# A change to a kernel

A Trainium2 kernel in Tile. Each change is traced through the code before it is run; then its result is given, and at the end why.

## The inputs

From the reference program:

~~~python
kernel_name = 'mk_conv_seq_d2_conv_nchw512_64207e'
def setup_inputs(seed: int = 0):
    np.random.seed(seed)
    _w = jnp.asarray
    def _rec_inputs():
        import jax
        import jax.numpy as jnp
        _gk = jax.random.key(seed)
        x = -0.0002928 + 1 * jax.random.normal(jax.random.fold_in(_gk, 1), (8, 512, 32, 32), jnp.float32)
        return x
    x = _rec_inputs()
    def _L0_conv_setup():
        import jax, jax.numpy as jnp
        import numpy as np
        GROUPS = 8
        N_HEADS = 8
        EPS = 1e-05
        key = jax.random.key(seed)
        ks = jax.random.split(key, 3)
        B, C, H, W = (8, 512, 32, 32)
        x = jax.random.normal(ks[0], (B, C, H, W), dtype=jnp.float32)
        qkv_w = jax.random.normal(ks[1], (3 * C, C), dtype=jnp.float32) * (1.0 / np.sqrt(C))
        proj_w = jax.random.normal(ks[2], (C, C), dtype=jnp.float32) * (1.0 / np.sqrt(C))
        return {'x': x, 'norm_gamma': jnp.ones((C,), jnp.float32), 'norm_beta': jnp.zeros((C,), jnp.float32), 'qkv_w': qkv_w, 'qkv_b': jnp.zeros((3 * C,), jnp.float32), 'proj_w': proj_w, 'proj_b': jnp.zeros((C,), jnp.float32)}
    _L0_conv_all = _L0_conv_setup()
    _L0_conv_in = {k: v for k, v in _L0_conv_all.items() if k in ('norm_gamma', 'norm_beta', 'qkv_w', 'qkv_b', 'proj_w', 'proj_b', )}
    del _L0_conv_all
    def _L1_conv_setup():
        import jax, jax.numpy as jnp
        import numpy as np
        EPS = 1e-05
        GROUPS = 8
        NUM_HEADS = 8
        def _group_norm(x, w, b):
            B, C, H, W = x.shape
            xg = x.reshape(B, GROUPS, -1)
            mean = xg.mean(axis=-1, keepdims=True)
            var = xg.var(axis=-1, keepdims=True)
            xn = ((xg - mean) * jax.lax.rsqrt(var + EPS)).reshape(B, C, H, W)
            return xn * w[None, :, None, None] + b[None, :, None, None]
        key = jax.random.key(seed)
        ks = jax.random.split(key, 6)
        C = 512
        s = 1.0 / np.sqrt(C)
        return {'x': jax.random.normal(ks[0], (8, C, 32, 32), dtype=jnp.float32), 'gn_w': jnp.ones((C,), jnp.float32), 'gn_b': jnp.zeros((C,), jnp.float32), 'wq': jax.random.normal(ks[1], (C, C), jnp.float32) * s, 'bq': jnp.zeros((C,), jnp.float32), 'wk': jax.random.normal(ks[2], (C, C), jnp.float32) * s, 'bk': jnp.zeros((C,), jnp.float32), 'wv': jax.random.normal(ks[3], (C, C), jnp.float32) * s, 'bv': jnp.zeros((C,), jnp.float32), 'wp': jax.random.normal(ks[4], (C, C), jnp.float32) * s, 'bp': jnp.zeros((C,), jnp.float32)}
    _L1_conv_all = _L1_conv_setup()
    _L1_conv_in = {k: v for k, v in _L1_conv_all.items() if k in ('gn_w', 'gn_b', 'wq', 'bq', 'wk', 'bk', 'wv', 'bv', 'wp', 'bp', )}
    del _L1_conv_all
    return {
        "x": x,
        "L0_conv_norm_gamma": _L0_conv_in["norm_gamma"],
        "L0_conv_norm_beta": _L0_conv_in["norm_beta"],
        "L0_conv_qkv_w": _L0_conv_in["qkv_w"],
        "L0_conv_qkv_b": _L0_conv_in["qkv_b"],
        "L0_conv_proj_w": _L0_conv_in["proj_w"],
        "L0_conv_proj_b": _L0_conv_in["proj_b"],
        "L1_conv_gn_w": _L1_conv_in["gn_w"],
        "L1_conv_gn_b": _L1_conv_in["gn_b"],
        "L1_conv_wq": _L1_conv_in["wq"],
        "L1_conv_bq": _L1_conv_in["bq"],
        "L1_conv_wk": _L1_conv_in["wk"],
        "L1_conv_bk": _L1_conv_in["bk"],
        "L1_conv_wv": _L1_conv_in["wv"],
        "L1_conv_bv": _L1_conv_in["bv"],
        "L1_conv_wp": _L1_conv_in["wp"],
        "L1_conv_bp": _L1_conv_in["bp"],
    }
~~~

## The kernel

This version passes the check below. Parts that the changes do not touch are left out, as marked.

~~~python
from collections import deque
from contextlib import ExitStack
import concourse.bass as bass
import concourse.tile as tile
from concourse import mybir
from concourse._compat import with_exitstack
from concourse.masks import make_identity
F32 = mybir.dt.float32
I32 = mybir.dt.int32
AF = mybir.ActivationFunctionType
ALU = mybir.AluOpType
AX = mybir.AxisListType
ET = mybir.EngineType
PSUM = bass.MemoryType.PSUM
DRAM = bass.MemoryType.DRAM
P = 128
B, C, H, W = 8, 512, 32, 32
S = H * W
NH = 8
HD = C // NH
GROUPS = 8
EPS = 1e-5
SCALE = HD ** -0.5
NC = C // P
NT = S // P
HALF = S // 2
HP = NH // 2
NVEC = 6 * NC
GAMMA, BETA, BQ, BK, BP, BV = (i * NC for i in range(6))
SUM_LIMIT = 1e10
LEAD = 2
RP = 32
NQ = P // RP
CH = C // 2
A11, A12, A22, S1, S2, S3, S4 = range(7)
NW = 7
K, V, Q, O = range(4)
FACTOR = {1: A11, 2: A12, 3: S4, 4: A22, 5: S1, 6: S2, 7: S3}
ORDER = (1, 5, 6, 2, 7, 3, 4)
OUTER = (1, 2, 6, 5, 7, 3, 4)
QT = HALF // 2
RING = 8
class Env:
    def vec(self, layer, which, cc):
        at = layer * NVEC + which + cc
        return self.vec_sb[:, at : at + 1]
def make_constants(nc, const, env, vecs):
    env.vec_sb = const.tile([P, 2 * NVEC], F32, name="vec_sb")
    nc.sync.dma_start(env.vec_sb, vecs)
    gsize = C // GROUPS
    env.blk = const.tile([P, P], F32, name="blk")
    nc.gpsimd.memset(env.blk, 0.0)
    for g in range(P // gsize):
        sl = slice(g * gsize, (g + 1) * gsize)
        nc.gpsimd.memset(env.blk[sl, sl], 1.0 / gsize)
    env.neg_half = const.tile([P, NC], F32, name="neg_half")
    nc.gpsimd.memset(env.neg_half, -0.5)
@with_exitstack
def fast_path(
    ctx: ExitStack, tc: tile.TileContext, env: Env, x: bass.AP, wqkv: list, wp: list,
    out: bass.AP,
):
    nc = tc.nc
    xpool = ctx.enter_context(tc.tile_pool(name="xpool", bufs=2))
    acts = ctx.enter_context(tc.tile_pool(name="acts", bufs=1))
    epool = ctx.enter_context(tc.tile_pool(name="epool", bufs=LEAD + 2))
    apool = ctx.enter_context(tc.tile_pool(name="apool", bufs=2))
    small = ctx.enter_context(tc.tile_pool(name="small", bufs=2))
    dram = ctx.enter_context(tc.tile_pool(name="dram", bufs=2, space=DRAM))
    ring = ctx.enter_context(tc.tile_pool(name="ring", bufs=RING))
    wdram = ctx.enter_context(tc.tile_pool(name="wdram", bufs=1, space=DRAM))
    ps, turns = {}, [0]
    out_bias = acts.tile([P, 2, NC], F32, name="out_bias")
    bias_step = acts.tile([P, 2, 2, 2], F32, name="bias_step")
    lmax = acts.tile([RP, RP], F32, name="lmax")
    nc.gpsimd.memset(lmax, 1.0)
    rmax = acts.tile([RP, RP], F32, name="rmax")
    nc.gpsimd.memset(rmax, 1.0)
    jobs = [(b0 + i, layer) for b0 in range(0, B, 2) for layer in range(2) for i in range(2)]
    xs = {}
    todo = []
    clock = [0.0]
    def later(delay, fn):
        todo.append((clock[0] + delay, fn))
    def advance(us):
        clock[0] += us
        due = [t for t in todo if t[0] <= clock[0]]
        for t in due:
            todo.remove(t)
            t[1]()
    def banks(half, use):
        if half in ps:
            ps.pop(half)[0].__exit__(None, None, None)
        turns[0] += 1
        guard = tc.tile_pool(
            name=f"ps{half}_{turns[0]}", bufs=2 if use == "two" else 1, space=PSUM,
            side=("left", "right")[half], reuse_waits="tile",
        )
        ps[half] = (guard, guard.__enter__())
    def two_banks(tag, name):
        return ps[0 if tag == "sc" else 1][1].tile([P, 2, HALF], F32, tag=tag, name=name)
    def bank(half, tag, name):
        return ps[half][1].tile([P, HALF], F32, tag=tag, name=name)
    def raw_block(layer, which, i, j):
        if which == O:
            w, at = wp[layer], 0
        else:
            w, at = wqkv[layer], {Q: 0, K: C, V: 2 * C}[which]
        cols = slice(at + i * CH, at + (i + 1) * CH)
        return w[j * CH : (j + 1) * CH, cols].rearrange("(cc p) o -> p cc o", p=P)
    factors, deep = {}, {}
    def load_blocks(w, layer, which):
        for at, i, j in ((A11, 0, 0), (A12, 0, 1), (A22, 1, 1), (S3, 1, 0)):
            nc.sync.dma_start(w[:, at], raw_block(layer, which, i, j))
    def factor(w, part):
        if part == 0:
            nc.vector.tensor_add(w[:, S1], w[:, S3], w[:, A22])
        elif part == 1:
            nc.vector.tensor_sub(w[:, S2], w[:, S1], w[:, A11])
        elif part == 2:
            nc.vector.tensor_sub(w[:, S3], w[:, A11], w[:, S3])
        else:
            nc.vector.tensor_sub(w[:, S4], w[:, A12], w[:, S2])
    def store_factors(w, layer, which):
        keep = wdram.tile([P, NW, 2, CH], F32, name=f"keep_{which}_{layer}")
        nc.sync.dma_start(keep, w)
        factors[which, layer] = keep
    plan, held, raw = deque(), {}, set()
    def fetch():
        if not plan:
            return
        key = plan.popleft()
        n, which, o = key
        layer = jobs[n][1]
        w = ring.tile([P, NW, P], F32, tag="w", name=f"w_{which}_{n}_{o}")
        held[key] = w
        src = factors[which, layer][:, FACTOR[o]]
        if which in (V, O):
            nc.sync.dma_start(wide(w), src)
        elif (which, layer, o) in deep:
            nc.sync.dma_start(w, deep[which, layer, o])
        else:
            for at, i, j in ((A11, 0, 0), (A12, 0, 1), (A22, 1, 1), (S3, 1, 0)):
                nc.sync.dma_start(w[:, at], src[:, j, i * P : (i + 1) * P])
            raw.add(key)
    def prepare(key):
        if key not in raw:
            return
        raw.discard(key)
        n, which, o = key
        w = held[key]
        for part in range(4):
            factor(w, part)
        keep = wdram.tile([P, NW, P], F32, name=f"deep_{which}_{jobs[n][1]}_{o}")
        deep[which, jobs[n][1], o] = keep
        later(1.0, lambda: nc.sync.dma_start(keep, w))
    def used(key):
        del held[key]
        later(2.5, fetch)
    def wide(w):
        return w.rearrange("p a b -> p (a b)")[:, : 2 * CH].rearrange("p (cc o) -> p cc o", cc=2)
    def load_x(b):
        xs[b] = xpool.tile([P, NC, S], F32, tag="x", name=f"x_{b}")
        for cc in range(NC):
            nc.sync.dma_start(xs[b][:, cc, :], x[b, cc * P : (cc + 1) * P, :])
    def norm_steps(n, alone=False):
        b, layer = jobs[n]
        xt = xs[b]
        stats = small.tile([P, NC, 2, 6], F32, tag="stats", name=f"stats_{n}")
        mv = small.tile([P, NC, 2], F32, tag="mv", name=f"mv_{n}")
        dev = small.tile([P, NC], F32, tag="dev", name=f"dev_{n}")
        mean = small.tile([P, NC], F32, tag="mean", name=f"mean_{n}")
        var = small.tile([P, NC], F32, tag="var", name=f"var_{n}")
        mul = small.tile([P, NC], F32, tag="mul", name=f"mul_{n}")
        g0 = layer * NVEC + GAMMA
        def stat(cc):
            for sh in range(2):
                nc.vector.bn_stats(stats[:, cc, sh, :], xt[:, cc, sh * HALF : (sh + 1) * HALF])
            nc.vector.bn_aggr(mv[:, cc, :], stats[:, cc, :, :].rearrange("p s k -> p (s k)"))
        def group_mean(src, name):
            if alone:
                pm = bank(0, "z", name)
                nc.tensor.matmul(pm[:, :NC], env.blk, src, start=True, stop=True)
                return [(slice(0, P), pm[:, :NC])]
            pm = two_banks("sc", name)
            for h in range(2):
                r = slice(h * HD, (h + 1) * HD)
                nc.tensor.matmul(pm[r, h, :NC], env.blk[r, r], src[r], start=True, stop=True)
            return [(slice(h * HD, (h + 1) * HD), pm[h * HD : (h + 1) * HD, h, :NC]) for h in range(2)]
        def first():
            for r, pm in group_mean(mv[:, :, 0], f"pm_{n}"):
                nc.vector.tensor_copy(mean[r], pm)
            nc.vector.tensor_sub(dev, mv[:, :, 0], mean)
            nc.vector.tensor_mul(dev, dev, dev)
            nc.vector.tensor_add(dev, dev, mv[:, :, 1])
        def second():
            for r, pv in group_mean(dev, f"pvar_{n}"):
                nc.vector.tensor_scalar(var[r], pv, EPS, None, ALU.add)
            nc.gpsimd.tensor_tensor(var, var, env.neg_half, ALU.pow)
        def scale(cc):
            if cc == 0:
                nc.vector.tensor_mul(mul, var, env.vec_sb[:, g0 : g0 + NC])
                xn[0] = acts.tile([P, NC, S], F32, tag="xn", name=f"xn_{n}")
            nc.vector.tensor_scalar(
                xn[0][:, cc, :], xt[:, cc, :], mean[:, cc : cc + 1], mul[:, cc : cc + 1],
                ALU.subtract, ALU.mult,
            )
        def shift(cc):
            nc.scalar.activation(
                xn[0][:, cc, :], xn[0][:, cc, :], AF.Identity, bias=env.vec(layer, BETA, cc)
            )
        reads = [lambda cc=cc: stat(cc) for cc in range(NC)]
        steps = [first, second]
        for cc in range(NC + 1):
            def both(cc=cc):
                if cc > 0:
                    shift(cc - 1)
                if cc < NC:
                    scale(cc)
            steps.append(both)
        return reads, steps
    xn, tx, to = [None], [None], [None]
    qt, kt, vt = [None], [None], [None]
    def combine(src, t, part):
        b11, b12 = src[:, 0:2, :HALF], src[:, 0:2, HALF:]
        b21, b22 = src[:, 2:4, :HALF], src[:, 2:4, HALF:]
        if part == 0:
            nc.vector.tensor_sub(t[:, 0], b12, b11)
        elif part == 1:
            nc.vector.tensor_sub(t[:, 1], b22, t[:, 0])
        elif part == 2:
            nc.vector.tensor_sub(b12, b22, b12)
        else:
            nc.vector.tensor_sub(t[:, 2], b21, t[:, 1])
    def right(src, t, o):
        if o in (4, 5, 6):
            return t[:, {5: 0, 6: 1, 4: 2}[o]]
        rows = 0 if o in (1, 7) else 2
        cols = slice(0, HALF) if o in (1, 2) else slice(HALF, S)
        return src[:, rows : rows + 2, cols]
    def inner_sums(part, direct):
        if direct:
            d = deep_x[0]
            r = xn[0].rearrange("p (j a) (t b e) -> p j a t b e", a=2, t=2, b=2)
            def blk(a, b):
                return r[:, :, a, :, b, :]
            def at(c):
                return d[:, c].rearrange("p (j t) e -> p j t e", j=2)
        else:
            d = deep_t[0]
            r = tx[0].rearrange("p k a (b e) -> p k a b e", b=2)
            def blk(a, b):
                return r[:, :, a, b, :]
            def at(c):
                return d[:, c]
        if part == 0:
            nc.vector.tensor_sub(at(0), blk(0, 1), blk(0, 0))
        elif part == 1:
            nc.vector.tensor_sub(at(1), blk(1, 1), at(0))
        elif part == 2:
            nc.vector.tensor_sub(at(2), blk(1, 1), blk(0, 1))
        else:
            nc.vector.tensor_sub(at(3), blk(1, 0), at(1))
    def chain(product, put5, put, z, y, u, w):
        def step(o):
            product(o, {1: z, 5: w, 6: z, 2: y, 7: z, 3: u, 4: z}[o], o in (1, 5))
            if o == 1:
                nc.scalar.copy(y, z)
            elif o == 5:
                put5(w)
            elif o == 6:
                nc.scalar.copy(u, z)
            elif o == 2:
                put(0, 0, y)
            elif o == 7:
                put(1, 1, z)
            elif o == 3:
                put(0, 1, u)
            else:
                put(1, 0, z)
        return step
    def half_phase(n, which, src, t, group, order):
        steps = []
        for i in range(2):
            z, y, u, w = (bank(i, b, f"{b}_{which}_{n}_{i}") for b in "zyuv")
            steps.append(chain(*group(i), z, y, u, w))
        thunks = []
        for o in order:
            key = (n, which, o)
            thunks.append(lambda o=o: (steps[0](o), advance(1.72)))
            def second(o=o, key=key):
                steps[1](o)
                if key in held:
                    used(key)
                advance(1.72)
            thunks.append(second)
        return thunks
    def v_phase(n, order, first=None):
        vt[0] = acts.tile([P, NT, C], F32, tag="v", name=f"v_{n}")
        dst, src = vt[0], xn[0]
        def group(i):
            s5 = epool.tile([P, 2, HALF], F32, tag="e", name=f"s5_{n}_{i}")[:, 0, :]
            def product(o, ps, start):
                w = first[:, FACTOR[o]] if first is not None else wide(held[n, V, o])
                r = right(src, tx[0], o)
                for ti in range(2):
                    t0 = (2 * i + ti) * P
                    for cc in range(2):
                        nc.tensor.matmul(
                            ps[:, ti * CH : (ti + 1) * CH], r[:, cc, t0 : t0 + P], w[:, cc, :],
                            start=(start and ti == 0 and cc == 0), stop=(cc == 1),
                            skip_group_check=True,
                        )
            def tokens(ps):
                return ps.rearrange("p (t c) -> p t c", t=2)
            def put(oh, sh, ps):
                t0 = sh * NT // 2 + 2 * i
                to_ = dst[:, t0 : t0 + 2, oh * CH : (oh + 1) * CH]
                if sh == 0:
                    nc.scalar.copy(to_, tokens(ps))
                else:
                    nc.vector.tensor_add(to_, tokens(ps), tokens(s5))
            return product, lambda ps: nc.scalar.copy(s5, ps), put
        return half_phase(n, V, src, tx, group, order)
    def proj_phase(n):
        b, layer = jobs[n]
        xt, src = xs[b], qt[0]
        def group(i):
            s5 = epool.tile([P, 2, HALF], F32, tag="e", name=f"s5o_{n}_{i}")
            def at(oh, sh):
                return xt[:, 2 * oh + i, sh * HALF : (sh + 1) * HALF]
            def product(o, ps, start):
                w = wide(held[n, O, o])
                r = right(src, to[0], o)
                for cc in range(2):
                    nc.tensor.matmul(
                        ps, w[:, cc, i * P : (i + 1) * P], r[:, cc, :],
                        start=(start and cc == 0), stop=(cc == 1), skip_group_check=True,
                    )
            def put5(ps):
                for oh in range(2):
                    nc.vector.tensor_add(s5[:, oh, :], ps, at(oh, 1))
            def put(oh, sh, ps):
                oc = 2 * oh + i
                more = s5[:, oh, :] if sh == 1 else at(oh, 0)
                nc.vector.scalar_tensor_tensor(
                    at(oh, sh), ps, out_bias[:, layer, oc : oc + 1], more, ALU.add, ALU.add
                )
                if layer == 1:
                    cols = slice(sh * HALF, (sh + 1) * HALF)
                    nc.sync.dma_start(out[b, oc * P : (oc + 1) * P, cols], at(oh, sh))
            return product, put5, put
        return half_phase(n, O, src, to, group, ORDER)
    def deep_phases(n):
        layer = jobs[n][1]
        dst = {}
        chains = [(K, o) for o in OUTER] + [(Q, o) for o in OUTER]
        tiles = {}
        def begin(c):
            which, o = chains[c]
            if o == OUTER[0]:
                name = "k" if which == K else "q"
                dst[which] = acts.tile([P, NC, S], F32, tag=name, name=f"{name}_{n}")
                (kt if which == K else qt)[0] = dst[which]
            if c + 2 < len(chains):
                prepare((n,) + chains[c + 2])
            e = epool.tile([P, 2, HALF], F32, tag="e", name=f"p_{n}_{c}")
            tiles[which, o] = e
            s5 = small.tile([P, QT], F32, tag="s5", name=f"s5_{n}_{c}", bufs=3)
            half = c % 2
            z, y, u, w = (
                bank(half, b, f"{b}d_{n}_{c}")[:, :QT] for b in ("vyuz", "zyuv")[(c // 2) % 2]
            )
            r = right(xn[0], tx[0], o)
            if o in (4, 5, 6):
                sums = deep_t[0][:, :, {5: 0, 6: 1, 4: 2}[o], :]
            else:
                at = {1: 0, 7: 1, 2: 2, 3: 3}[o]
                sums = deep_x[0][:, :, at, :]
            moving = {
                1: r[:, 0, :QT], 2: r[:, 1, :QT], 3: r[:, 1, QT:],
                5: sums[:, 0, :], 6: sums[:, 1, :], 7: sums[:, 2, :], 4: sums[:, 3, :],
            }
            lhs = held[n, which, o]
            def bias(oo):
                if o in (1, 6, 7):
                    return None
                if o == 3:
                    return bias_step[:, layer, int(which == Q), oo : oo + 1]
                oc = oo if o == 2 else 2 + oo
                return env.vec(layer, BK if which == K else BQ, oc)
            def product(i, ps, start):
                nc.tensor.matmul(
                    ps, lhs[:, FACTOR[i], :], moving[i], start=start, stop=True,
                    skip_group_check=True,
                )
            def put(oo, ph, ps):
                to_ = e[:, oo, ph * QT : (ph + 1) * QT]
                b = bias(oo)
                if ph == 0:
                    if b is None:
                        nc.scalar.copy(to_, ps)
                    else:
                        nc.scalar.activation(to_, ps, AF.Identity, bias=b)
                elif b is None:
                    nc.vector.tensor_add(to_, ps, s5)
                else:
                    nc.vector.scalar_tensor_tensor(to_, ps, b, s5, ALU.add, ALU.add)
            return chain(product, lambda ps: nc.scalar.copy(s5, ps), put, z, y, u, w)
        def end(c):
            which, o = chains[c]
            used((n, which, o))
            d = dst[which]
            def quarter(oh, sh):
                return d[:, 2 * oh : 2 * oh + 2, sh * HALF : (sh + 1) * HALF]
            def p(k):
                return tiles[which, k]
            if o == 2:
                nc.vector.tensor_add(quarter(0, 0), p(1), p(2))
            elif o == 6:
                nc.vector.tensor_add(p(6), p(6), p(1))
            elif o == 5:
                nc.vector.tensor_add(quarter(0, 1), p(6), p(5))
            elif o == 7:
                nc.vector.tensor_add(p(7), p(7), p(6))
                nc.vector.tensor_add(quarter(1, 1), p(7), p(5))
            elif o == 3:
                nc.vector.tensor_add(quarter(0, 1), quarter(0, 1), p(3))
            elif o == 4:
                nc.vector.tensor_add(quarter(1, 0), p(7), p(4))
        live = {}
        def thunk(c, j):
            def go():
                if j == 0:
                    live[c] = begin(c)
                live[c](ORDER[j])
                if j == 6:
                    end(c)
                advance(0.43)
            return go
        at = sorted((7 * c + 2 * j, c, j) for c in range(len(chains)) for j in range(7))
        return [thunk(c, j) for _, c, j in at]
    def plain_weights(n):
        layer = jobs[n][1]
        w = acts.tile([P, NC, C], F32, tag="deep", name="w_last")
        nc.sync.dma_start(w, wp[layer].rearrange("(cc p) o -> p cc o", p=P))
        return w
    def plain_proj(n, w):
        b, layer = jobs[n]
        xt = xs[b]
        for sh in range(2):
            cols = slice(sh * HALF, (sh + 1) * HALF)
            for oc in range(NC):
                ps = bank(sh, "zyuv"[oc], f"pp_{n}_{sh}_{oc}")
                for cc in range(NC):
                    nc.tensor.matmul(
# ... lines 457 to 459 left out
                nc.vector.scalar_tensor_tensor(
                    xt[:, oc, cols], ps, out_bias[:, layer, oc : oc + 1], xt[:, oc, cols],
                    ALU.add, ALU.add,
                )
                nc.sync.dma_start(out[b, oc * P : (oc + 1) * P, cols], xt[:, oc, cols])
                advance(3.5)
    class Attention:
        def __init__(self, n):
            self.n, self.q, self.k, self.v = n, qt[0], kt[0], vt[0]
            if n + 1 == len(jobs):
                self.groups = [(hp, sh) for sh in range(2) for hp in range(HP)]
            else:
                self.groups = [(hp, sh) for hp in range(HP) for sh in range(2)]
            self.steps = [(g, kc) for g in range(len(self.groups)) for kc in range(NT)]
            self.es, self.acc, self.po = {}, {}, {}
        def scores(self, i):
# ... lines 476 to 480 left out
            for h in range(2):
                for j in range(2):
                    r = slice(j * HD, (j + 1) * HD)
                    k0 = kc * P + h * HD
                    nc.tensor.matmul(
                        sc[h * HD : (h + 1) * HD, j, :], k[r, hp, k0 : k0 + HD],
                        q[r, hp, sh * HALF : (sh + 1) * HALF], start=True, stop=True,
                    )
            e = epool.tile([P, 2, HALF], F32, tag="e", name=f"e_{n}_{i}")
            nc.scalar.activation(e, sc, AF.Exp, scale=SCALE)
            es[i] = e
            if kc == 1:
                acc[g] = apool.tile([P, 2, HALF], F32, tag="acc", name=f"acc_{n}_{g}")
# ... lines 494 to 512 left out
        def finish(self, g):
# ... lines 514 to 518 left out
            r = small.tile([P, RP], F32, tag="r", name=f"r_{n}_{g}")
            nc.vector.tensor_reduce(
                r, a.rearrange("p j (b e) -> p (j b) e", e=RP), AX.X, ALU.add,
                apply_transpose=True,
            )
            lr = small.tile([RP, NQ, RP], F32, tag="lr", name=f"lr_{n}_{g}")
            for i in range(NQ):
                nc.sync.dma_start(lr[:, i, :], r[i * RP : (i + 1) * RP, :])
            p = po.pop(g)
            px = apool.tile([P, HALF], F32, tag="px", name=f"px_{n}_{g}")
            nc.scalar.copy(px, p[:, 0, :])
            nc.vector.tensor_add(q[:, hp, cols], p[:, 1, :], px)
            rd = dram.tile([2, HALF], F32, tag="rd", name=f"rd_{n}_{g}")
            rb = apool.tile([P, HALF], F32, tag="rb", name=f"rb_{n}_{g}")
            def invert():
                lt = small.tile([RP, RP], F32, tag="lt", name=f"lt_{n}_{g}")
                ri = small.tile([RP, RP], F32, tag="ri", name=f"ri_{n}_{g}")
                rt = small.tile([RP, RP], F32, tag="rt", name=f"rt_{n}_{g}")
                nc.vector.tensor_reduce(lt, lr.rearrange("p a b -> p b a"), AX.X, ALU.add)
                nc.vector.reciprocal(ri, lt)
                nc.vector.transpose(rt, ri)
                nc.sync.dma_start(rd.rearrange("j (b e) -> (j b) e", e=RP), rt)
                nc.vector.tensor_max(lmax, lmax, lt)
                nc.vector.tensor_max(rmax, rmax, ri)
                for j in range(2):
                    nc.sync.dma_start(
                        rb[j * HD : (j + 1) * HD, :], rd[j : j + 1, :].to_broadcast([HD, HALF])
                    )
            def normalise():
                nc.vector.tensor_mul(q[:, hp, cols], q[:, hp, cols], rb)
            ends = g + 1 == len(groups)
            later(6.0 if ends else 7.6, invert)
            later(11.5 if ends else 14.6, normalise)
        def run(self, chores):
            steps = self.steps
            for i in range(2, len(steps) + LEAD):
                if i < len(steps):
                    self.scores(i)
                self.values(i - LEAD)
                g, kc = steps[i - LEAD]
                if kc == NT - 1:
                    self.finish(g)
# ... lines 561 to 564 left out
    def judge():
        nc.vector.tensor_max(lmax, lmax, rmax)
        worst = small.tile([RP, RP], F32, tag="worst", name="worst")
        nc.vector.tensor_copy(worst, lmax)
        nc.vector.tensor_reduce(worst[:, 0:1], lmax, AX.X, ALU.max)
        turned = small.tile([RP, RP], F32, tag="turned", name="turned")
        nc.vector.transpose(turned, worst)
        top = small.tile([1, 1], F32, tag="top", name="top")
        nc.vector.tensor_reduce(top, turned[0:1, :], AX.X, ALU.max)
        nc.vector.tensor_scalar(env.sound, top, SUM_LIMIT, None, ALU.is_le)
    def sums(n):
        def start():
            tx[0] = acts.tile([P, 3, 2, HALF], F32, tag="t", name=f"t_{n}")
            combine(xn[0], tx[0], 0)
        return [start] + [lambda part=part: combine(xn[0], tx[0], part) for part in (1, 2, 3)]
    def out_sums(n, src):
        def start():
            to[0] = acts.tile([P, 3, 2, HALF], F32, tag="k", name=f"to_{n}")
            combine(src, to[0], 0)
        later(12.6, start)
        for part in range(1, 4):
            later(12.6 + part * 1.7, lambda part=part: combine(src, to[0], part))
    def deep_sums(n, direct_at, other_at):
        def start():
            d = acts.tile([P, 4, 7, QT], F32, tag="deep", name=f"deep_{n}")
            deep_x[0], deep_t[0] = d[:, :, :4, :], d[:, :, 4:, :]
        later(direct_at - 0.1, start)
        for part in range(4):
            later(direct_at + 1.7 * part, lambda part=part: inner_sums(part, True))
            later(other_at + 1.7 * part, lambda part=part: inner_sums(part, False))
    def extend_plan(n):
        plan.extend((n, V, o) for o in ORDER)
        plan.extend((n - 1, O, o) for o in ORDER)
        plan.extend((n, which, o) for which in (K, Q) for o in OUTER)
    def first_blocks(w, layer, which, delay):
        for part in range(4):
            later(delay + 1.7 * part, lambda part=part: factor(w, part))
        later(delay + 6.0, lambda: store_factors(w, layer, which))
    def make_out_bias(w, layer):
        pb = two_banks("sc", f"pb_{layer}")
        for oc in range(NC):
            i, o0 = oc // 2, (oc % 2) * P
            for cc in range(NC):
                at = {(0, 0): A11, (0, 1): A12, (1, 0): S3, (1, 1): A22}[i, cc // 2]
                nc.tensor.matmul(
                    pb[:, 0, oc : oc + 1], w[:, at, cc % 2, o0 : o0 + P],
                    env.vec(layer, BV, cc), start=(cc == 0), stop=(cc == NC - 1),
                )
        a0 = layer * NVEC + BP
        nc.vector.tensor_add(out_bias[:, layer, :], pb[:, 0, :NC], env.vec_sb[:, a0 : a0 + NC])
    def first_factors(chores, which_layers):
        box = []
        def start():
            box.append(acts.tile([P, 2, NW, 2, CH], F32, tag="deep", name=f"raw_{len(factors)}"))
            for i, (which, layer) in enumerate(which_layers):
                load_blocks(box[0][:, i], layer, which)
        chores[3] = start
        at = 14
        for i, (which, layer) in enumerate(which_layers):
            if which == O:
                chores[at] = lambda i=i, layer=layer: make_out_bias(box[0][:, i], layer)
            for part in range(4):
                at += 4
                chores[at] = lambda i=i, part=part: factor(box[0][:, i], part)
            chores[at + 1] = lambda i=i, which=which, layer=layer: store_factors(
                box[0][:, i], layer, which
            )
# ... lines 632 to 641 left out
    v0 = acts.tile([P, NW, 2, CH], F32, tag="q", name="raw_v0")
    load_blocks(v0, 0, V)
    k0 = acts.tile([P, NW, 2, CH], F32, tag="k", name="raw_k0")
    load_blocks(k0, 0, K)
    load_x(1)
    for layer in range(2):
        for i, which in enumerate((BK, BQ)):
            a0 = layer * NVEC + which
            nc.gpsimd.tensor_sub(
                bias_step[:, layer, i, :], env.vec_sb[:, a0 : a0 + 2],
                env.vec_sb[:, a0 + 2 : a0 + 4],
            )
    reads, steps = norm_steps(0, alone=True)
    for step in reads + steps:
        step()
    t = sums(0)
    first = v_phase(0, (1, 2, 6, 5, 7, 3, 4), v0)
    for thunk in first[:4]:
        thunk()
    for step in (
        t[0], t[1], lambda: factor(v0, 0), lambda: factor(v0, 1), t[2], lambda: factor(v0, 2),
        lambda: factor(v0, 3), t[3],
    ):
        step()
    store_factors(v0, 0, V)
    first_blocks(k0, 0, K, 0.1)
    deep_sums(0, 7.0, 14.0)
    def second_blocks():
        q0 = acts.tile([P, NW, 2, CH], F32, tag="k", name="raw_q0")
        load_blocks(q0, 0, Q)
        first_blocks(q0, 0, Q, 6.0)
    def first_plan():
        plan.extend((0, K, o) for o in OUTER)
        for _ in range(len(OUTER)):
            fetch()
    def second_plan():
        plan.extend((0, Q, o) for o in OUTER)
        fetch()
    later(7.5, first_plan)
    later(9.0, second_blocks)
    for thunk in first[4:-1]:
        thunk()
    advance(0.0)
    rest = first[-1:]
    for n in range(-1, len(jobs)):
        last = n + 1 == len(jobs)
        if n >= 0:
            chores = {}
            if last:
                w = plain_weights(n)
            else:
                t = sums(n + 1)
                chores = dict(zip((4, 8, 12, 16), reads))
                chores.update(zip((24, 32, 36, 40, 44, 48, 52), steps))
                chores.update({56: t[0], 60: t[1]})
                more = {}
                if n == 0:
                    first_factors(more, [(O, 0), (V, 1)])
# ... lines 700 to 703 left out
                for i, fn in more.items():
                    while i in chores:
                        i += 1
                    chores[i] = fn
                chores[61] = lambda: (extend_plan(n + 1), [fetch() for _ in range(RING)])
            att.run(chores)
            banks(0, "one")
# ... lines 711 to 719 left out
            out_sums(n, qt[0])
            deep_sums(n + 1, 4.0, 27.0)
            for thunk in v_phase(n + 1, ORDER):
                thunk()
            proj = proj_phase(n)
            for thunk in proj[:-1]:
                thunk()
            rest = proj[-1:]
        both = deep_phases(n + 1)
        prepare((n + 1, K, OUTER[0]))
        prepare((n + 1, K, OUTER[1]))
        both[0]()
        rest[0]()
        if n >= 0 and jobs[n][1] == 1 and jobs[n][0] + 2 < B:
            load_x(jobs[n][0] + 2)
        reads = steps = []
        if n + 2 < len(jobs):
            reads, steps = norm_steps(n + 2)
            if jobs[n + 2][1] == 1:
                for i, step in enumerate(reads):
                    later(9.0 + 6.0 * i, step)
                reads = []
        for i, thunk in enumerate(both[1:-3]):
            if n < 0 and i == 14:
                second_plan()
            thunk()
        att_n = n + 1
        banks(0, "two")
        att = Attention(att_n)
        att.scores(0)
        both[-3]()
        att.scores(1)
        both[-2]()
        both[-1]()
        banks(1, "two")
    for half in (1, 0):
        ps.pop(half)[0].__exit__(None, None, None)
@with_exitstack
def general_path(
    ctx: ExitStack, tc: tile.TileContext, env: Env, x: bass.AP, wqkv: list, wp: list,
    bv: bass.AP, out: bass.AP,
):
    nc = tc.nc
    QB = 256
    QPB = QB // P
    const = ctx.enter_context(tc.tile_pool(name="gconst", bufs=1))
    xpool = ctx.enter_context(tc.tile_pool(name="gx", bufs=1))
    acts = ctx.enter_context(tc.tile_pool(name="gacts", bufs=1))
    ppool = ctx.enter_context(tc.tile_pool(name="gp", bufs=4))
    ptpool = ctx.enter_context(tc.tile_pool(name="gpt", bufs=2))
    small = ctx.enter_context(tc.tile_pool(name="gsmall", bufs=2))
    ps_sc = ctx.enter_context(tc.tile_pool(name="gps_sc", bufs=2, space=PSUM))
    ps_tp = ctx.enter_context(tc.tile_pool(name="gps_tp", bufs=2, space=PSUM))
    ps_acc = ctx.enter_context(tc.tile_pool(name="gps_acc", bufs=2, space=PSUM))
    ident = const.tile([P, P], F32, name="ident")
    make_identity(nc, ident)
    wqkv_sb = [const.tile([P, NC, 3 * C], F32, name=f"wqkv_sb{i}") for i in range(2)]
    wp_sb = [const.tile([P, NC, C], F32, name=f"wp_sb{i}") for i in range(2)]
    bv_sb = [const.tile([P, C], F32, name=f"bv_gb{i}") for i in range(2)]
    for i in range(2):
        nc.sync.dma_start(wqkv_sb[i], wqkv[i].rearrange("(cc p) o -> p cc o", p=P))
        nc.sync.dma_start(wp_sb[i], wp[i].rearrange("(cc p) o -> p cc o", p=P))
        nc.sync.dma_start(bv_sb[i], bv[i : i + 1, :].to_broadcast([P, C]))
    def group_norm(layer, xt):
        stats = small.tile([P, NC, 2, 6], F32, tag="stats", name=f"gstats{layer}")
        mv = small.tile([P, NC, 2], F32, tag="mv", name=f"gmv{layer}")
        for cc in range(NC):
# ... lines 787 to 789 left out
        pm = ps_acc.tile([P, 512], F32, tag="acc", name=f"gpm{layer}")
        nc.tensor.matmul(pm[:, :NC], env.blk, mv[:, :, 0], start=True, stop=True)
        mean = small.tile([P, NC], F32, tag="mean", name=f"gmean{layer}")
        nc.vector.tensor_copy(mean, pm[:, :NC])
        dev = small.tile([P, NC], F32, tag="dev", name=f"gdev{layer}")
# ... lines 795 to 797 left out
        pv = ps_acc.tile([P, 512], F32, tag="acc", name=f"gpvar{layer}")
        nc.tensor.matmul(pv[:, :NC], env.blk, dev, start=True, stop=True)
        var = small.tile([P, NC], F32, tag="var", name=f"gvar{layer}")
        nc.vector.tensor_scalar(var, pv[:, :NC], EPS, None, ALU.add)
        nc.gpsimd.tensor_tensor(var, var, env.neg_half, ALU.pow)
        mul = small.tile([P, NC], F32, tag="mul", name=f"gmul{layer}")
        g0 = layer * NVEC + GAMMA
        nc.vector.tensor_mul(mul, var, env.vec_sb[:, g0 : g0 + NC])
        xn = acts.tile([P, NC, S], F32, tag="xn", name=f"gxn{layer}")
        for cc in range(NC):
# ... lines 808 to 815 left out
    def projections(layer, xn):
        w = wqkv_sb[layer]
        q = acts.tile([P, NC, S], F32, tag="q", name=f"gq{layer}")
        k = acts.tile([P, NC, S], F32, tag="k", name=f"gk{layer}")
        v = acts.tile([P, NT, C], F32, tag="v", name=f"gv{layer}")
        for oc in range(NC):
            for which, dst, bias in ((0, q, BQ), (1, k, BK)):
                for sh in range(2):
                    cols = slice(sh * HALF, (sh + 1) * HALF)
                    o0 = which * C + oc * P
                    ps = ps_acc.tile([P, 512], F32, tag="acc", name=f"gpqk{layer}_{oc}_{which}_{sh}")
# ... lines 827 to 831 left out
                    if which == 0:
                        nc.vector.tensor_scalar(
                            dst[:, oc, cols], ps, env.vec(layer, bias, oc), SCALE, ALU.add, ALU.mult
                        )
                    else:
# ... lines 837 to 839 left out
        for t in range(NT):
            ps = ps_acc.tile([P, 512], F32, tag="acc", name=f"gpv{layer}_{t}")
# ... lines 842 to 848 left out
    def attention(layer, q, k, v):
        for hp in range(HP):
            for qb in range(S // QB):
                tag = f"{layer}_{hp}_{qb}"
                pT = [
                    ptpool.tile([P, NT, QB], F32, tag="pT", name=f"gpT{tag}_{j}") for j in range(2)
                ]
                for ql in range(QPB):
                    q0 = qb * QB + ql * P
                    for j in range(2):
                        rows = slice(j * HD, (j + 1) * HD)
                        sc = ps_sc.tile([P, S], F32, tag="sc", name=f"gsc{tag}_{ql}_{j}")
                        for sh in range(2):
                            cols = slice(sh * HALF, (sh + 1) * HALF)
                            nc.tensor.matmul(
                                sc[:, cols], q[rows, hp, q0 : q0 + P], k[rows, hp, cols],
                                start=True, stop=True,
                            )
                        nmax = small.tile([P, 1], F32, tag="nmax", name=f"gnmax{tag}_{ql}_{j}")
                        rsum = small.tile([P, 1], F32, tag="rsum", name=f"grsum{tag}_{ql}_{j}")
                        nc.vector.tensor_reduce(nmax, sc, AX.X, ALU.max, negate=True)
                        e = ppool.tile([P, S], F32, tag="e", name=f"ge{tag}_{ql}_{j}")
# ... lines 871 to 873 left out
                        for half in range(2):
                            tp = ps_tp.tile([P, 4, P], F32, tag="tp", name=f"gtp{tag}_{ql}_{j}_{half}")
# ... lines 876 to 881 left out
                po = ps_acc.tile([P, 512], F32, tag="acc", name=f"gpo{tag}")
# ... lines 883 to 890 left out
    def project_out(layer, o, xt):
        for oc in range(NC):
            for sh in range(2):
                cols = slice(sh * HALF, (sh + 1) * HALF)
                ps = ps_acc.tile([P, 512], F32, tag="acc", name=f"gpp{layer}_{oc}_{sh}")
# ... lines 896 to 900 left out
                nc.vector.scalar_tensor_tensor(
                    xt[:, oc, cols], ps, env.vec(layer, BP, oc), xt[:, oc, cols], ALU.add, ALU.add
                )
    with tc.For_i(0, B, 1) as b:
        xt = xpool.tile([P, NC, S], F32, tag="x", name="gxt")
        nc.sync.dma_start(xt, x[bass.ds(b, 1)].rearrange("o (cc p) s -> p (o cc) s", p=P))
        for layer in range(2):
            xn = group_norm(layer, xt)
            q, k, v = projections(layer, xn)
            attention(layer, q, k, v)
            project_out(layer, q, xt)
        nc.sync.dma_start(out[bass.ds(b, 1)].rearrange("o (cc p) s -> p (o cc) s", p=P), xt)
@with_exitstack
def tile_two_attention_blocks(
    ctx: ExitStack,
    tc: tile.TileContext,
    x: bass.AP,
# ... lines 918 to 922 left out
):
    nc = tc.nc
    env = Env()
    const = ctx.enter_context(tc.tile_pool(name="const", bufs=1))
    env.sound = const.tile([1, 1], I32, name="sound")
# ... lines 928 to 933 left out
def kernel(**inputs):
# ... lines 935 to 939 left out
    def cols(v):
        return v.reshape(-1, P).T
# ... lines 942 to 963 left out
    d = {
        name: nc.dram_tensor(name, v.shape, mybir.dt.from_np(v.dtype), kind="ExternalInput").ap()
        for name, v in arrays.items()
    }
    out = nc.dram_tensor("out_dram", (B, C, S), F32, kind="ExternalOutput").ap()
# ... lines 969 to 976 left out
~~~

## The check

Each version is built for the chip and then run in the instruction-level simulator with its race detector on. The run must end, and the outputs must be finite and agree with the reference within bounds. A version can fail by a data race, a semaphore race, a deadlock, NaN or inf, wrong values, a read of memory that it has not written, or a refusal by the build. The simulator fills memory that was never written with NaN and refuses most reads of bytes that still belong to an earlier tile. Tile gives a tile its slot at its first write; tiles of one tag take their slots in the order in which the code first writes them, while other ready work may be reordered; a deadlock over slots is found when the kernel is built.

## Change 1, to the kernel above

~~~diff
--- before.py
+++ after.py
@@ -32,7 +32,7 @@
 RP = 32
 NQ = P // RP
 CH = C // 2
-A11, A12, A22, S1, S2, S3, S4 = range(7)
+A11, S3, A12, A22, S1, S2, S4 = range(7)
 NW = 7
 K, V, Q, O = range(4)
 FACTOR = {1: A11, 2: A12, 3: S4, 4: A22, 5: S1, 6: S2, 7: S3}
@@ -63,7 +63,7 @@
     nc = tc.nc
     xpool = ctx.enter_context(tc.tile_pool(name="xpool", bufs=2))
     acts = ctx.enter_context(tc.tile_pool(name="acts", bufs=1))
-    epool = ctx.enter_context(tc.tile_pool(name="epool", bufs=LEAD + 2))
+    epool = ctx.enter_context(tc.tile_pool(name="epool", bufs=LEAD + 3))
     apool = ctx.enter_context(tc.tile_pool(name="apool", bufs=2))
     small = ctx.enter_context(tc.tile_pool(name="small", bufs=2))
     dram = ctx.enter_context(tc.tile_pool(name="dram", bufs=2, space=DRAM))
@@ -110,8 +110,9 @@
         return w[j * CH : (j + 1) * CH, cols].rearrange("(cc p) o -> p cc o", p=P)
     factors, deep = {}, {}
     def load_blocks(w, layer, which):
-        for at, i, j in ((A11, 0, 0), (A12, 0, 1), (A22, 1, 1), (S3, 1, 0)):
-            nc.sync.dma_start(w[:, at], raw_block(layer, which, i, j))
+        for i in range(2):
+            for j in range(2):
+                nc.sync.dma_start(w[:, 2 * j + i], raw_block(layer, which, i, j))
     def factor(w, part):
         if part == 0:
             nc.vector.tensor_add(w[:, S1], w[:, S3], w[:, A22])
@@ -127,7 +128,7 @@
         factors[which, layer] = keep
     plan, held, raw = deque(), {}, set()
     def fetch():
-        if not plan:
+        if not plan or len(held) == RING:
             return
         key = plan.popleft()
         n, which, o = key
@@ -140,8 +141,7 @@
         elif (which, layer, o) in deep:
             nc.sync.dma_start(w, deep[which, layer, o])
         else:
-            for at, i, j in ((A11, 0, 0), (A12, 0, 1), (A22, 1, 1), (S3, 1, 0)):
-                nc.sync.dma_start(w[:, at], src[:, j, i * P : (i + 1) * P])
+            nc.sync.dma_start(wide(w), src)
             raw.add(key)
     def prepare(key):
         if key not in raw:
@@ -415,27 +415,35 @@
                 return d[:, 2 * oh : 2 * oh + 2, sh * HALF : (sh + 1) * HALF]
             def p(k):
                 return tiles[which, k]
+            def add(to_, a, b):
+                outer.append(lambda: nc.vector.tensor_add(to_, a, b))
             if o == 2:
-                nc.vector.tensor_add(quarter(0, 0), p(1), p(2))
+                add(quarter(0, 0), p(1), p(2))
             elif o == 6:
-                nc.vector.tensor_add(p(6), p(6), p(1))
+                add(p(6), p(6), p(1))
             elif o == 5:
-                nc.vector.tensor_add(quarter(0, 1), p(6), p(5))
+                add(quarter(0, 1), p(6), p(5))
             elif o == 7:
-                nc.vector.tensor_add(p(7), p(7), p(6))
-                nc.vector.tensor_add(quarter(1, 1), p(7), p(5))
+                add(p(7), p(7), p(6))
+                add(quarter(1, 1), p(7), p(5))
             elif o == 3:
-                nc.vector.tensor_add(quarter(0, 1), quarter(0, 1), p(3))
+                add(quarter(0, 1), quarter(0, 1), p(3))
             elif o == 4:
-                nc.vector.tensor_add(quarter(1, 0), p(7), p(4))
+                add(quarter(1, 0), p(7), p(4))
         live = {}
+        outer = deque()
         def thunk(c, j):
             def go():
                 if j == 0:
                     live[c] = begin(c)
                 live[c](ORDER[j])
+                if ORDER[j] in (7, 3) and outer:
+                    outer.popleft()()
                 if j == 6:
                     end(c)
+                    if c + 1 == len(chains):
+                        while outer:
+                            outer.popleft()()
                 advance(0.43)
             return go
         at = sorted((7 * c + 2 * j, c, j) for c in range(len(chains)) for j in range(7))
@@ -599,13 +607,13 @@
     def first_blocks(w, layer, which, delay):
         for part in range(4):
             later(delay + 1.7 * part, lambda part=part: factor(w, part))
-        later(delay + 6.0, lambda: store_factors(w, layer, which))
+        later(delay + 5.3, lambda: store_factors(w, layer, which))
     def make_out_bias(w, layer):
         pb = two_banks("sc", f"pb_{layer}")
         for oc in range(NC):
             i, o0 = oc // 2, (oc % 2) * P
             for cc in range(NC):
-                at = {(0, 0): A11, (0, 1): A12, (1, 0): S3, (1, 1): A22}[i, cc // 2]
+                at = 2 * (cc // 2) + i
                 nc.tensor.matmul(
                     pb[:, 0, oc : oc + 1], w[:, at, cc % 2, o0 : o0 + P],
                     env.vec(layer, BV, cc), start=(cc == 0), stop=(cc == NC - 1),
@@ -663,22 +671,25 @@
         lambda: factor(v0, 3), t[3],
     ):
         step()
-    store_factors(v0, 0, V)
-    first_blocks(k0, 0, K, 0.1)
-    deep_sums(0, 7.0, 14.0)
+    for part in range(4):
+        factor(k0, part)
+    store_factors(k0, 0, K)
+    deep_sums(0, 0.5, 7.5)
     def second_blocks():
         q0 = acts.tile([P, NW, 2, CH], F32, tag="k", name="raw_q0")
         load_blocks(q0, 0, Q)
-        first_blocks(q0, 0, Q, 6.0)
+        first_blocks(q0, 0, Q, 8.0)
     def first_plan():
         plan.extend((0, K, o) for o in OUTER)
         for _ in range(len(OUTER)):
             fetch()
     def second_plan():
         plan.extend((0, Q, o) for o in OUTER)
-        fetch()
-    later(7.5, first_plan)
+        while len(held) < RING and plan:
+            fetch()
+    later(12.0, first_plan)
     later(9.0, second_blocks)
+    later(35.0, lambda: store_factors(v0, 0, V))
     for thunk in first[4:-1]:
         thunk()
     advance(0.0)
@@ -735,12 +746,8 @@
         reads = steps = []
         if n + 2 < len(jobs):
             reads, steps = norm_steps(n + 2)
-            if jobs[n + 2][1] == 1:
-                for i, step in enumerate(reads):
-                    later(9.0 + 6.0 * i, step)
-                reads = []
         for i, thunk in enumerate(both[1:-3]):
-            if n < 0 and i == 14:
+            if n < 0 and i == 32:
                 second_plan()
             thunk()
         att_n = n + 1
~~~

### Trace

1. The diff, in its order:
 - Constants: the weight-slot indices become A11=0, S3=1, A12=2, A22=3, S1=4, S2=5, S4=6.
 - `epool`: 4 slots become 5, each 4096 B per partition.
 - `load_blocks`: the target slot becomes `2 * j + i`.
 - `fetch`: a new return at `len(held) == RING`. The raw branch becomes one DMA into `wide(w)`.
 - `deep_phases`: the Vector adds of `end` go to a deque `outer`, popped at o = 7 and o = 3.
 - `first_blocks`: the store moves from +6.0 to +5.3.
 - `make_out_bias`: its index becomes `2 * (cc // 2) + i`.
 - Prologue: k0 is factored at once, `deep_sums(0, 0.5, 7.5)`, q0 delay 8.0, `first_plan` at 12.0, v0's store at 35.0, and `second_plan` fills the ring and runs at `i == 32` instead of 14.
 - Norm reads of layer-1 jobs are no longer spread by `later`.

2. Do the renumbered slots match the loads? (i,j) = (0,0) goes to 0 = A11, (1,0) to 1 = S3, (0,1) to 2 = A12 and (1,1) to 3 = A22. That is the old mapping by name. In `make_out_bias`, (i, cc//2) = (1,0) gives 1 = S3 and (0,1) gives 2 = A12. Both agree.

3. Does `nc.sync.dma_start(wide(w), src)` place the same blocks? `wide` takes the first 512 of 896 elements as cc*256 + o. Element (cc=j, o=i*128+r) is at (2j+i)*128 + r, so it falls in slot 2j+i. Shapes are [P,2,256] on both sides. The four raw blocks are right, while slots 4, 5 and 6 are left to `factor`, which for a ring tile only `prepare` calls.

4. SBUF space, bytes per partition, with small tiles padded to 32 B:
 - const: 192+512+32+32 = 768; xpool 32768.
 - acts: xn, q, k, v 65536; t 12288; deep 28672; the small ones 320; total 106816.
 - epool 20480; apool (acc, px, rb) 16384; ring 8*3584 = 28672.
 - small: stats 384, mv 64, dev/mean/var/mul 256, s5 3072, r 256, lr 1024, lt/ri/rt 768, worst/turned 512, top 64; total 6400.
 The sum is 212288. The Trainium skill's page on SBUF gives 224 KiB less 16 KiB of descriptor scratch, which is about 208 KiB, so about 500 B remain. Left-out lines of `values` and `finish` could hold another tile; the printed tiles fit.

5. Does the deferred `outer` queue starve `epool`? For the K chains, the position is 7c + 2j. Add 2 pops at 22, add 6 at 29, add 5 at 36, the two adds of 7 at 43 and 45, add 3 at 50. First writes of tiles: c=5 at 41, with p(6), p(5), p(7) live, so four slots; c=6 at 48, after p(5) is done at 45. At most five are needed. The closures evaluate `p(k)` at `end`, before any rebinding. The last chain drains the deque. No cycle appears.

6. Can the guard in `fetch` lose a key? `used` does `del held[key]` and then schedules one `fetch`. After a fill to 8, each missing entry has one pending fetch, and a skipped call means the ring is full. No key is lost this way.

7. Prologue clock. `first[:4]` brings the clock to 6.88. Then `second_blocks` is due at 15.88, `first_plan` at 18.88, the v0 store at 41.88. Nine thunks of 1.72 run the clock to 22.36. `second_blocks` runs at 17.2, so q0's factors are due at 25.2, 26.9, 28.6, 30.3 and its store at 30.5. `first_plan` has run before `prepare((n + 1, K, OUTER[0]))`, so the K keys 0 and 1 are in `raw` and are prepared. `factors[K, 0]` was stored earlier.

8. Does the new k tile collide with q0, both of tag "k"? After `both[0]` and `rest[0]` the clock is 24.51, and each thunk adds 0.43. q0's store is emitted after index 14. k's first write is the pop at position 22, index 19, later in the code. Tag "q": v0's store at 41.88 precedes q's first write at position 71, clock about 53. Both orders hold.

9. Is each Q key in `raw` when `prepare` asks for it? `begin(c)` runs `prepare((n,) + chains[c + 2])`, and `chains[7]` is (Q, 1), so `begin(5)` asks for (0, Q, 1). The index of `begin(5)`, at position 35, follows by counting positions below 35: c0 to c3 give 7 each (the largest is 33), and c4 gives 28, 30, 32, 34. That makes 32 entries, so `begin(5)` is `both[32]`. The loop is `enumerate(both[1:-3])`, so `both[32]` has i = 31, and `i == 32` runs `second_plan` just before `both[33]`.

10. So `begin(5)` comes one thunk before `second_plan`. At that call `plan` holds no Q key, and (0, Q, 1) is not in `raw`. The line `if key not in raw: return` leaves silently. Could an earlier `later(2.5, fetch)` have fetched it? No: `plan` gets Q keys for job 0 only in `second_plan`, so those calls return at `not plan`. With the old `i == 14` the plan was extended long before.

11. What follows for (0, Q, 1)? `second_plan` sees held = 3, since chains 0 to 3 ended at 12, 19, 26, 33, and fetches five keys, (0, Q, 1) first. `deep` has no such entry, so it takes the raw branch: only 512 of 896 elements are written, and `raw.add(key)`. `begin(6)` prepares `chains[8]`, (Q, 2), and later calls move on. The only other printed prepares name K. Nothing prepares (0, Q, 1).

12. `begin(7)` takes `lhs = held[n, which, o]`, which exists, so there is no KeyError. Product 1 reads slot 0, written. Product 5, the second in ORDER, reads `lhs[:, FACTOR[5], :]` = slot 4, elements 512 to 639, which this tile never had written. Products 6 and 4 read slots 5 and 6 likewise, and product 7 reads an unfactored slot 1. The tile is the eighth allocation of the ring: a fresh slot holds bytes never written (NaN fill), a reused one holds a finished K tile's bytes. Either way the read is of bytes the tile does not own as data.

13. Remaining places. The factor-to-store gap is 5.1 against 5.3, and todo order keeps the factor first. `factor(k0, part)` reads tracked tiles. The norm reads left undeferred go into `chores` at 4, 8, 12, 16. For job 1, (1, Q, 1) is raw again, and its prepare comes after its fetch.

14. Weighing: the missing prepare is fixed by Python trace order, so it holds on every schedule. The space total is tight but fits on printed lines. The forecast is a read of unwritten or stale ring bytes by the PE at the second product of the first Q chain. NaN in q would be the form if only values were looked at.

Verdict before the run: it reads memory that it has not written, or goes out of bounds (chance of passing: 3 in 100).

### Result

The version read memory that it had not written, or went out of bounds.

~~~text
RuntimeError: Attempt to read data for sbuf tensor w_2_0_1_464 (id: 57) accessed memory that's uninitialized
~~~

## Trying a fix

Steps 9 to 12 found this fault: `w_2_0_1` is the ring tile of Q (2), job 0, o = 1. The repair has to fill the plan before `begin(5)`, `both[32]`; at `i == 31` chain 3 has already ended, so five slots remain available.

~~~diff
--- before.py
+++ after.py
@@ -748,5 +748,5 @@
             reads, steps = norm_steps(n + 2)
         for i, thunk in enumerate(both[1:-3]):
-            if n < 0 and i == 32:
+            if n < 0 and i == 31:
                 second_plan()
             thunk()
~~~

With 31, (0, Q, 1) is fetched and in `raw` when `begin(5)` prepares it, so slots 4 to 6 are written before the first Q chain. Held is still 3, so five keys fit, and q0's store at 30.5 is emitted well before the clock of about 37.8. The other two Q keys follow from chains 4 and 5. The remaining risk is SBUF space in left-out lines, or a later fault that the early stop hid. Chance of passing: 88 in 100.

The patched version passed the check.

The pass confirms that fetching before `begin(5)` is enough in the simulator; the patched version was not run on a chip. The patch cures the fault: the factors are now computed, with no order beyond what the single `prepare` needs. It gives up one thunk of the delay that the change gave `second_plan`, and nothing else of the change. A call of `prepare((n + 1, Q, OUTER[0]))` right after `second_plan()` would be another place (not run), so "has to fill the plan before `begin(5)`" above is too strict: the key needs a `prepare` after its fetch and before product 5 of the first Q chain reads slot 4.

## Why change 1 failed

The deciding rule comes from the code: a raw key must be fetched before its only `prepare`, because `if key not in raw: return` leaves silently and no later call repeats it. Before the change, `i == 14` put `second_plan` well ahead of `begin(5)`. A chip would be harmed (not run): by the code, the PE would multiply stale bytes as weights, and product 7 would use a raw `S3`.

The trace in hindsight. Steps 9 and 10 decided it; steps 11 and 12 followed it to the unwritten slot. Step 12 is false in "Products 6 and 4 read slots 5 and 6": `FACTOR[4]` is `A22` = 3, a loaded slot, while product 3 reads `S4` = 6. The result settles that step's choice between a fresh and a reused slot: the message says uninitialized, which fits the eighth tile of eight slots. Step 4 left room for hidden tiles in `values` and `finish`; the build got past allocation, and the patched version showed no second fault.

To carry over. When a change delays the call that queues and fetches keyed tiles, count the thunk index of the first `prepare` for each key against the new trigger index, since a guard that returns silently hides a missed preparation.
